# A change to a kernel

A Trainium2 kernel in raw Bass. Each change is traced through the code before it is run; then its result is given, and at the end why.

## The inputs

The reference program's inputs, by name, type and shape:

~~~text
L0_attn_x: float32 [8, 512, 128]
L0_attn_proj_mat: float32 [8, 128]
L0_attn_Wq: float32 [128, 128]
L0_attn_bq: float32 [128]
L0_attn_Wk: float32 [128, 128]
L0_attn_bk: float32 [128]
L0_attn_Wv: float32 [128, 128]
L0_attn_bv: float32 [128]
L0_attn_Wo: float32 [128, 128]
L0_attn_bo: float32 [128]
L0_ffn_W1: float32 [8, 128, 512]
L0_ffn_b1: float32 [8, 512]
L0_ffn_W2: float32 [8, 512, 128]
L0_ffn_b2: float32 [8, 128]
L0_ffn_Wr: float32 [128, 8]
L0_ffn_br: float32 [8]
~~~

## The kernel

This version passes the check below. Parts that the changes do not touch are left out, as marked.

~~~python
import math
from contextlib import ExitStack
import concourse.bass as bass
from concourse import mybir
F32 = mybir.dt.float32
U32 = mybir.dt.uint32
BF16 = mybir.dt.bfloat16
F16 = mybir.dt.float16
ALU = mybir.AluOpType
ACT = mybir.ActivationFunctionType
AX = mybir.AxisListType
P = 128
BATCH, LEN = 8, 512
LT = LEN // P
TILES = BATCH * LT
HEADS, DH = 16, 8
HG = 4
G = HEADS // HG
PADH = P // G
FEAT = 128
SPL = 3
PADW = PADH + DH
STK = SPL * SPL * DH
EXP, HID, HT = 8, 512, 4
UC = 1024
UNITS = 2 * HG * G * LEN // UC
HALF = UNITS // 2
# ... lines 28 to 34 stand in the diff
MAGIC = 12582912.0
TWO_PI = 6.2831850051879883
EPS = 1e-5
KV_SCALE = 1.0 / FEAT
MAGIC_LAST = 0.5 - 1.0 / 256
TOPK = 2
ROWS = BATCH * LEN
REGION = ROWS + P
XW = P + 3
N_TILES = 72
UNROLL = 8
RING_X = UNROLL
QUAD = UNROLL // 2
# ... lines 48 to 51 left out
W_RING = 4
EARLY_TILES = 40
EARLY_BATCHES = 6
BIAS_E = EXP // 2
# ... lines 56 to 61 left out
def build(nc, x, proj, Wq, bq, Wk, bk, Wv, bv, Wo, bo, W1, b1, W2, b2, Wr, br,
          c_ident, c_negi, c_mask, c_iota, c_base, c_tile, c_tri, c_tok, c_pad, out):
    parts_dram = nc.dram_tensor("parts_dram", [BATCH, 2, SPL, P, LEN], BF16).ap()
# ... lines 65 to 69 left out
    with ctx:
        def sb(name, shape, dt=F32):
            return ctx.enter_context(nc.sbuf_tensor(name, shape, dt))
        def sem(name):
            return ctx.enter_context(nc.semaphore(name))
        ident = sb("ident", [P, P])
# ... lines 76 to 93 left out
        wr_s = sb("wr_s", [P, EXP])
        br_bc = sb("br_bc", [P, EXP])
        iota = sb("iota", [P, EXP])
# ... lines 97 to 102 stand in the diff
        pad_rows = sb("pad_rows", [P, XW])
        rows_s = sb("rows_s", [P, LT, XW])
        ends_u = sb("ends_u", [P, EXP], U32)
# ... lines 106 to 161 left out
        assert free_at[0] >= BATCH * TOPK * LEN
        tflat = qk_f[:, :, :].rearrange("p s n -> p (s n)")
        table_at = [0]
# ... lines 165 to 177 stand in the diff
        mv_f = take(BATCH * LT * 2).rearrange("p (r t n) -> p r t n", r=BATCH, t=LT)
        rstd_f = take(BATCH * LT).rearrange("p (r t) -> p r t", r=BATCH)
        shift_f = take(BATCH * LT).rearrange("p (r t) -> p r t", r=BATCH)
        ang = ctx.enter_context(nc.psum_tensor("ang", [P, 3, UC], F32))
        misc = ctx.enter_context(nc.psum_tensor("misc", [P, 2, 512], F32))
        banks = [ang[:, i // 2, (i % 2) * 512:(i % 2) * 512 + 512] for i in range(6)] + \
                [misc[:, i, :] for i in range(2)]
# ... lines 185 to 187 left out
        s = {n: sem(n) for n in (
            "k_in", "qv_in", "bias_in", "proj_in", "negi_in", "late_in", "wload", "xload", "xin_in", "v_zero", "consts",
            "raw_T", "raw_ev", "pad_ok", "setup", "sel_0", "sel_ok", "sel_mm", "sel_ev",
            "angles", "rounded", "reduced", "sines", "sq_v", "sq_p",
            "xT_mm", "xT_ev", "q_mm", "q_ev", "k_mm", "k_ev", "v_mm", "v_ev", "split", "parts_out",
# ... lines 193 to 200 stand in the diff
            "held",
        )}
        stk_in = [[sem(f"stk_in{side}{g}") for g in range(HG)] for side in range(2)]
# ... lines 204 to 207 left out
        def wait(eng, name, per, b, off):
            sm = s[name] if isinstance(name, str) else name
            if isinstance(b, int):
                if per * b + off > 0:
                    eng.wait_ge(sm, per * b + off)
            else:
                eng.wait_ge(sm, b * per + off)
# ... lines 215 to 223 left out
                eng.wait_ge(s["xb_p"], n + 1 - on_dve)
        def back(i, r, n):
            return (i, r - n) if r >= n else (i - 1, r - n + UNROLL)
# ... lines 227 to 232 stand in the diff
            last = N_TILES // UNROLL
            for i in range(last + 1):
                steps(i, i == 0, i == last)
        def entries(engine, table, i, most):
            cols = table[0:1, i * UNROLL:(i + 1) * UNROLL] if isinstance(i, int) \
                else table[0:1, bass.ds(i * UNROLL, UNROLL)]
            return nc.values_load_multi_w_load_instructions(cols, engines=[engine], min_val=0, max_val=most)[1]
# ... lines 240 to 242 left out
        def split(eng, b, side):
# ... lines 244 to 247 left out
            eng.tensor_tensor(f, f, p[:, 0, :], ALU.subtract).then_inc(s["split"], 1)
            hold(eng, "split", 6, b, n + 1)
            eng.tensor_copy(p[:, 1, :], f).then_inc(s["split"], 1)
            wait(eng, "split", 6, b, n + 2)
            eng.tensor_tensor(p[:, 2, :], f, p[:, 1, :], ALU.subtract).then_inc(s["split"], 1)
        def add_bo(eng, b):
# ... lines 254 to 256 left out
            eng.tensor_tensor(xb, xb, over(bo_bc[:, :].unsqueeze(1), [P, LT, P]), ALU.add).then_inc(s["bo_ok"], 1)
        @block.sync
        def _(sp):
            sp.dma_start(w_raw[:, 0, :], Wk).then_inc(s["k_in"], 16)
            sp.dma_start(w_raw[:, 1, :], Wq).then_inc(s["qv_in"], 16)
            sp.dma_start(pr[:, 0, :], proj.unsqueeze(0).broadcast_to([SPL * SPL, DH, FEAT])).then_inc(s["proj_in"], 16)
# ... lines 263 to 266 left out
            ):
                sp.dma_start(dst, src).then_inc(s["late_in"], 16)
            def stack(b):
                def write(side):
                    hold(sp, "split", 6, b, 3 * side + 3)
                    dst = parts_dram[b, side].rearrange("i r n -> r i n")
                    sp.dma_start(dst, parts[:, side, :, :]).then_inc(s["parts_out"], 16)
                    hold(sp, "parts_out", 32, b, 16 * side + 16)
                def read(side, hg):
                    hold(sp, "angles", UNITS, b, HALF * side + 2 * hg + 2 - UNITS)
                    rows = parts_dram[b, side].rearrange("i (d h) n -> (i d) (h n)", d=DH)
                    src = rows[:, hg * G * LEN:(hg + 1) * G * LEN]
                    for j in range(SPL):
                        sp.dma_start(stk[j * SPL * DH:(j + 1) * SPL * DH, side, hg, :, :].rearrange("p g n -> p (g n)"),
                                     src).then_inc(stk_in[side][hg], 16)
# ... lines 282 to 291 left out
            for t in range(BATCH):
                sp.dma_start(x_all[:, t * LT:(t + 1) * LT, :], x_rows[t]).then_inc(s["xload"], 16)
            sp.dma_start(wr_s[:, :], Wr).then_inc(s["wload"], 16)
# ... lines 295 to 300 stand in the diff
            for q in range(LT):
                sp.dma_start(rows_s[q * P // LT:(q + 1) * P // LT, :, P:P + 2], own[q]).then_inc(s["wload"], 16)
            def load_second(lo, hi):
                for x_e in range(lo, hi):
                    sp.dma_start(experts[:, x_e, AT_W2:AT_B2].rearrange("p (j d) -> p j d", j=HT),
                                 W2[x_e].rearrange("(j p) d -> p j d", p=P)).then_inc(s["w2_in"], 16)
            def load_first(lo, hi):
                sp.dma_start(experts[:, lo:hi, 0:HID], W1[lo:hi].rearrange("e d h -> d e h")).then_inc(s["w1_in"], 16)
            for b in range(1, BATCH - 1):
# ... lines 310 to 315 left out
                if b == 3:
                    sp.dma_start(experts[:, :, AT_B2:AT_B1], b2.unsqueeze(0).broadcast_to([P, EXP, P]))\
                        .then_inc(s["b2_in"], 16)
            stack(BATCH - 1)
            sp.dma_start(routed_dram[EXP * REGION:EXP * REGION + P, :], pad_rows[:, :]).then_inc(s["pads_in"], 16)
            sp.wait_ge(s["tab_ok"], 2)
            rows = entries(mybir.EngineType.SP, tab_row, 0, (EXP + 1) * REGION - P)
            sp.wait_ge(s["scattered"], 16 * TOPK * LT * EARLY_BATCHES)
# ... lines 324 to 332 left out
            for i in range(1, N_TILES // UNROLL):
                if i == EARLY_TILES // UNROLL:
                    sp.wait_ge(s["pads_at"], 1)
                    ends = nc.values_load_multi_w_load_instructions(
# ... lines 337 to 342 left out
                rows = entries(mybir.EngineType.SP, tab_row, i, (EXP + 1) * REGION - P)
# ... lines 344 to 356 left out
        def _(pe):
# ... lines 358 to 361 left out
            def x_T(b, *free):
# ... lines 363 to 365 left out
                for t in range(LT):
                    mm = pe.transpose(misc[:, 0, t * P:(t + 1) * P], x_in[:, t, :], ident[:, :])
# ... lines 368 to 373 left out
            def v_product(b, bank, *free):
                wait(pe, *free)
                for t in range(LT):
                    mm = pe.matmul(misc[:, bank, t * P:(t + 1) * P], xT[:, t * P:(t + 1) * P], wT[:, 2, :],
# ... lines 378 to 381 left out
            for i in (1, 2):
                mm = pe.transpose(raw_bank[1][:, (i - 1) * P:i * P], w_raw[:, i, :], ident[:, :])
# ... lines 384 to 429 left out
            def reduce_turns(b, ph, u):
                wait(pe, "rounded", UNITS, b, u + 1)
                for t in range(2):
                    mm = pe.matmul(ang[:, slot(ph, u), t * 512:(t + 1) * 512], negi[:, :],
                                   turns[:, u % 2, t * 512:(t + 1) * 512], start=False, stop=True,
                                   skip_group_check=True)
# ... lines 436 to 439 left out
            def kv_product(b, u, *free):
# ... lines 441 to 445 left out
                for t in range(2):
                    for g in range(G):
                        at = (t * G + g) * FEAT
                        mm = pe.matmul(misc[32 * g:32 * g + 32, 0, 0:2 * FEAT].rearrange("p (a m) -> p a m", a=2),
# ... lines 450 to 452 left out
                                       skip_group_check=True)
                mm.then_inc(s["kvT_mm"], 1)
            def kv_turn(b):
# ... lines 456 to 459 left out
                for t in range(LT):
                    mm = pe.matmul(o[:, P:2 * P], minus_2[:, :], dense(v_pad[:, t, :, :]),
# ... lines 462 to 467 left out
            def out_product(b, hg, a, *free):
# ... lines 469 to 473 left out
                if hg == 0 and a == 0:
                    wait(pe, "kv_ev", 1, b, 1)
                    wait(pe, *free)
                for g in range(G):
                    mm = pe.matmul(misc[32 * g:32 * g + 32, 1, :], kv_pad[:, a, g, hg * PADH:(hg + 1) * PADH],
                                   feats[:, 2 * hg + g // 2, a, (g % 2) * LEN:(g % 2 + 1) * LEN],
                                   start=(hg == 0 and a == 0), stop=(hg == HG - 1 and a == 1),
                                   skip_group_check=True)
                if a == 1:
                    mm.then_inc(s["out_mm"], 1)
            def wo_product(b):
                wait(pe, "out_ev", 1, b, 1)
                for t in range(LT):
                    mm = pe.matmul(misc[:, 1, t * P:(t + 1) * P], outT[:, t * P:(t + 1) * P], woT[:, :],
                                   start=True, stop=True)
                mm.then_inc(s["wo_mm"], 1)
            def rows_T(b, *free):
                wait(pe, "xn_ok", 1, b, 1)
                wait(pe, *free)
                for t in range(LT):
                    mm = pe.transpose(misc[:, 1, t * P:(t + 1) * P], rows_s[:, t, 0:P], ident[:, :])
                mm.then_inc(s["xr_mm"], 1)
            def logits(b, *free):
                wait(pe, "xr_ev", 1, b, 1)
                wait(pe, *free)
                for t in range(LT):
                    mm = pe.matmul(misc[:, 1, t * EXP:(t + 1) * EXP], xr_T[:, t * P:(t + 1) * P], wr_s[:, :],
                                   start=True, stop=True)
                mm.then_inc(s["lg_mm"], 1)
            def ranks(b, *free):
                wait(pe, "picked", 1, b, 1)
                wait(pe, *free)
                o = misc[:, 1, :]
                n = LT * EXP
                pe.matmul(o[:, 0:n], tri[:, :], picks[:, :], start=True, stop=False, skip_group_check=True)
                for t in range(1, LT):
                    pe.matmul(o[:, t * EXP:n], ones_b[:, :], picks[:, 0:n - t * EXP],
                              start=False, stop=False, skip_group_check=True)
                for t in range(LT):
# ... lines 513 to 518 stand in the diff
                wait(pe, *free)
                for x_e in range(h * BIAS_E, (h + 1) * BIAS_E):
                    at = (x_e % BIAS_E) * P
                    for j in range(HT):
                        b1_col = b1_s[:, x_e * HT + j:x_e * HT + j + 1]
                        mm = pe.matmul(misc[32 * j:32 * j + 32, 0, at:at + P], b1_col.broadcast_to([P, 32]),
                                       experts[:, x_e, AT_W2 + j * P:AT_W2 + (j + 1) * P],
                                       start=True, stop=True, skip_group_check=True)
                mm.then_inc(s["bp_mm"], 1)
            def bias_final(h, *free):
                pe.wait_ge(s["bp_ev"], h + 1)
                wait(pe, *free)
                pe.matmul(misc[:, 1, :], part_32[:, :].broadcast_to([P, P]), bias_part[h], start=True, stop=True)\
                    .then_inc(s["b2_mm"], 1)
            def body(b, ph):
                first = isinstance(b, int) and b == 0
                last = isinstance(b, int) and b == BATCH - 1
                for u in range(UNITS):
# ... lines 537 to 541 left out
                    if last and u == 0:
                        bias_partial(0, "v_ev", 1, b, 1)
                    if u == 1 and not last:
# ... lines 545 to 553 left out
                    if last and u in (6, 7):
                        bias_final(u - 6, *(("y_ok", 1, b, 0) if u == 6 else ("b2_ok", 1, 0, 1)))
                    if last and u == 2:
                        bias_partial(1, "bp_ev", 1, 0, 1)
                    for step in (k for k, at in enumerate(KV_LAST if last else KV_STEP) if at == u):
                        kv_product(b, step, *(("raw_ev", 1, b, 3) if first else ("bp_ev", 1, 0, 2) if last
# ... lines 560 to 562 left out
                    if u == 6 and not last:
                        project(0, 1, b + 1, *(("v_ev", 1, b, 1) if first else ("y_ok", 1, b, 0)))
                    if u == 7 and not last:
# ... lines 566 to 571 stand in the diff
                        kv_turn(b)
                        if not first:
                            ranks(b - 1, "lg_ok", 1, b, 0)
                    if u == 13:
                        out_product(b, 0, 0, *(("q_ev", 1, b, 2) if first else ("based", 1, b, 0)))
# ... lines 577 to 580 left out
                    if u == 15:
                        out_product(b, 1, 1)
                        if not last:
# ... lines 584 to 591 left out
            def x_turn(i, r):
# ... lines 593 to 596 left out
                pe.transpose(xT_bank[r % 2][:, 0:P], xg[:, r % RING_X, 0:P], ident[:, :]).then_inc(s["xT_t"], 1)
            def first_layer(i, r):
# ... lines 599 to 603 left out
                for j in range(HT):
                    mm = pe.matmul(h_bank[r % 2][:, j * P:(j + 1) * P], w_now[:, r % W_RING, j * P:(j + 1) * P],
                                   xgT[:, r % 2, :], start=True, stop=True)
                mm.then_inc(s["h_t"], 1)
            def second_layer(i, r):
                wait(pe, "h_e", UNROLL, i, r + 1)
                wait(pe, "y_e", UNROLL, i, r - 1)
                for j in range(HT):
                    mm = pe.matmul(y_bank[r % 2][:, 0:P], hidT[:, r % 2, j * P:(j + 1) * P],
                                   w_now[:, r % W_RING, AT_W2 + j * P:AT_W2 + (j + 1) * P],
                                   start=(j == 0), stop=(j == HT - 1))
                mm.then_inc(s["y_t"], 1)
            def steps(i, head, tail):
                for r in range(UNROLL):
# ... lines 618 to 622 left out
                    if n == 11:
                        rows_T(e - 1, "y_ok", 1, e, 0)
                    if n == 14:
# ... lines 626 to 631 stand in the diff
                                         and i == N_TILES // UNROLL - 1):
                        x_turn(i, r + 2)
            reduce_turns(e, e % RING, -1)
# ... lines 635 to 640 left out
            tile_steps(steps)
        @block.scalar
        def _(act):
            def out_evac(b):
# ... lines 645 to 647 left out
                act.activation(outT[:, :], misc[:, 1, :], ACT.Identity, bias=c_sum[:, :]).then_inc(s["out_ev"], 1)
            def proj_evac(b, side, bank):
                wait(act, "kq"[side] + "_mm", 1, b, 1)
                wait(act, "split", 6, b, 3 * side - 3)
                wait(act, "parts_out", 32, b, 16 * side - 16)
                act.activation(parts[:, side, 0, :], misc[:, bank, :], ACT.Identity,
                               bias=bqk_t[:, side:side + 1], scale=TURN)
                act.activation(qk_f[:, side, :], misc[:, bank, :], ACT.Identity,
                               bias=bqk_t[:, side:side + 1], scale=TURN).then_inc(s["kq"[side] + "_ev"], 1)
# ... lines 657 to 666 left out
            def rows_evac(b):
                wait(act, "xr_mm", 1, b, 1)
                act.activation(xr_T[:, :], misc[:, 1, :], ACT.Copy).then_inc(s["xr_ev"], 1)
# ... lines 670 to 674 left out
            def normalize(b):
                wait(act, "ln_shift", 1, b, 1)
                wait(act, "scattered", 16 * TOPK * LT, b, 0)
                for t in range(LT):
                    ins = act.activation(rows_s[:, t, 0:P], y[:, t, :], ACT.Identity,
                                         bias=shift[:, t:t + 1], scale=rstd[:, t:t + 1])
# ... lines 681 to 694 left out
            for half in range(2):
                at = slice(half * LEN // 2, (half + 1) * LEN // 2)
                act.activation(stk[:, 0, 0, :, at], sel_out[0:STK, :, at], ACT.Copy).then_inc(s["sel_ev"], 1)
            def body(b, ph):
                first = isinstance(b, int) and b == 0
                last = isinstance(b, int) and b == BATCH - 1
# ... lines 701 to 765 left out
        def _(dve):
# ... lines 767 to 800 left out
            def chain(ins):
                n_set[0] += 1
                ins.then_inc(s["setup"], 1)
                dve.wait_ge(s["setup"], n_set[0])
# ... lines 805 to 859 left out
            def statistics(b):
                wait(dve, "y_ok", 1, b, 1)
                for t in range(LT):
                    ins = dve.bn_stats(stats[:, t, :], y[:, t, :])
                ins.then_inc(s["ln_stat"], 1)
            def moments(b):
                hold(dve, "ln_stat", 1, b, 1)
                for t in range(LT):
                    ins = dve.bn_aggr(mv[:, t, :], stats[:, t, :])
# ... lines 869 to 872 left out
                                  over(br_bc[:, :].unsqueeze(1), tile8), ALU.add).then_inc(s["lg_ok"], 1)
            def largest(b):
                hold(dve, "lg_ok", 1, b, 1)
                for t in range(LT):
                    ins = dve.max(top8[:, t, :], lg[:, t, :])
                ins.then_inc(s["top_ok"], 1)
            def which(b):
                hold(dve, "top_ok", 1, b, 1)
                for t in range(LT):
                    ins = dve.max_index(idx8[:, t, :], top8[:, t, :], lg[:, t, :])
                ins.then_inc(s["idx_ok"], 1)
            n_picks = LT * EXP
            def take_ranks(b):
                wait(dve, "rk_mm", 1, b, 1)
                wait(dve, "based", 1, b, 0)
                dve.tensor_tensor(slot_m[:, :, :], misc[:, 1, 0:n_picks].rearrange("p (t e) -> p t e", e=EXP),
                                  over(base[:, :].unsqueeze(1), tile8), ALU.add).then_inc(s["slot_ok"], 1)
            def move_base(b):
                wait(dve, "slot_ok", 1, b, 1)
                dve.tensor_tensor(base[:, :], misc[:, 1, n_picks:n_picks + EXP], base[:, :], ALU.add)\
                    .then_inc(s["based"], 1)
            def slot_numbers(b):
                wait(dve, "slotk_ok", 1, b, 1)
                with nc.allow_low_precision(reason="one whole number among zeros, kept exactly"):
                    dve.tensor_reduce(slots[:, :, :], slot_k[:, :, :, :], AX.X, ALU.add).then_inc(s["slots_ok"], 1)
            def residual(b):
                wait(dve, "wo_mm", 1, b, 1)
                dve.wait_ge(s["bo_ok"], BATCH)
                dve.wait_ge(s["wload"], 16 * N_WLOADS)
                xb = x_all[:, b * LT:(b + 1) * LT, :] if isinstance(b, int) else x_all[:, bass.ds(b * LT, LT), :]
                dve.tensor_tensor(y[:, :, :], misc[:, 1, :].rearrange("p (t d) -> p t d", t=LT), xb, ALU.add)\
                    .then_inc(s["y_ok"], 1)
            def wo_evac():
                dve.wait_ge(s["raw_T"], 3)
                b1_T = misc[:, 0, P:P + EXP * HT]
                dve.tensor_copy(b1_s[:, :], b1_T)
                dve.tensor_scalar(experts[:, :, AT_B1:WROW], b1_T.rearrange("p (e j) -> p e j", e=EXP), -1.0, None,
                                  ALU.mult).then_inc(s["b1_ok"], 1)
                dve.tensor_copy(woT[:, :], misc[:, 0, 0:P]).then_inc(s["raw_ev"], 1)
            def bias_add(h):
                dve.wait_ge(s["b2_mm"], h + 1)
                dve.wait_ge(s["b2_in"], 16)
                b2_h = experts[:, h * BIAS_E:(h + 1) * BIAS_E, AT_B2:AT_B1]
                dve.tensor_tensor(b2_h, misc[:, 1, :].rearrange("p (e d) -> p e d", e=BIAS_E), b2_h, ALU.add)\
                    .then_inc(s["b2_ok"], 1)
            n_rt = [0]
            def rchain(ins):
# ... lines 920 to 970 stand in the diff
            def body(b, ph):
                first = isinstance(b, int) and b == 0
                last = isinstance(b, int) and b == BATCH - 1
                for u in range(UNITS):
                    for step, piece in (() if first else BEFORE_ROUND):
                        if u == step:
                            piece(b - 1)
                    for step, piece in (LAST_ROUND if last else ()):
                        if u == step:
                            piece(u - LAST_ROUND[0][0])
# ... lines 981 to 983 left out
                    for step, piece in (() if first else AFTER_ROUND):
                        if u == step:
                            piece(b - 1)
                    if u == 14:
                        c_evac(b)
                    if not (first and u < 2):
                        square(b, u - 2)
# ... lines 991 to 996 stand in the diff
                        late_setup()
                        dve.wait_ge(s["v_zero"], 2)
# ... lines 999 to 1006 left out
                    if u == 15 and not last:
                        v_evac(b + 1, 0)
            sequences(body)
            e = BATCH
            square(e, -2)
# ... lines 1012 to 1018 stand in the diff
                dve.tensor_copy(xgT[:, r % 2, :], xT_bank[r % 2][:, 0:P]).then_inc(s["xT_e"], 1)
            def relu(i, r):
                wait(dve, "h_t", UNROLL, i, r + 1)
                wait(dve, "y_t", UNROLL, i, r - 1)
                cube = [P, HT, P]
                dve.tensor_tensor(hidT[:, r % 2, :].rearrange("p (j n) -> p j n", j=HT),
                                  h_bank[r % 2].rearrange("p (j n) -> p j n", j=HT),
                                  over(w_now[:, r % W_RING, AT_B1:WROW].unsqueeze(2), cube), ALU.max)\
                    .then_inc(s["h_e"], 1)
            def targets(i, q):
                at = slice(q * QUAD, (q + 1) * QUAD)
                now = 2 * QUAD * i + q * QUAD
                cols = (lambda v: v[:, now:now + QUAD].unsqueeze(2)) if isinstance(now, int) \
                    else (lambda v: v[:, bass.ds(now, QUAD)].unsqueeze(2))
# ... lines 1033 to 1035 left out
                dve.tensor_tensor(first_pick[:, at, :], xg[:, at, P:P + 1], cols(e_w), ALU.is_equal)
                dve.scalar_tensor_tensor(out=spare[:, at, :], in0=xg[:, at, P:P + 1], scalar=0.0, in1=cols(spare_f),
                                         op0=ALU.is_lt, op1=ALU.mult).then_inc(s["pick1"], 1)
                wait(dve, "pick1", TOPK, i, q + 1)
                dve.scalar_tensor_tensor(out=gap[:, at, :], in0=first_pick[:, at, :], scalar=-0.5,
                                         in1=xg[:, at, P + 2:XW], op0=ALU.add, op1=ALU.mult).then_inc(s["gap_ok"], 1)
                wait(dve, "gap_ok", TOPK, i, q + 1)
                dve.scalar_tensor_tensor(out=first_pick[:, at, :], in0=first_pick[:, at, :], scalar=-float(ROWS),
# ... lines 1044 to 1048 left out
            def output(i, r):
                wait(dve, "y_t", UNROLL, i, r + 1)
                wait(dve, "xbg_ok", UNROLL, i, r + 1)
# ... lines 1052 to 1061 left out
            def steps(i, head, tail):
# ... lines 1063 to 1089 left out
            for n in range(BATCH):
                dve.wait_ge(y_in_sem[n], 32)
                dve.tensor_tensor(y_back[:, n, 0, :, :], y_back[:, n, 0, :, :], y_back[:, n, 1, :, :], ALU.add)\
                    .then_inc(s["sum2"], 1)
                dve.wait_ge(s["sum2"], n + 1)
                for t in range(LT):
                    ins = dve.bn_stats(stats_f[:, n, t, :], y_back[:, n, 0, t, :])
                ins.then_inc(s["fin_stat"], 1)
                dve.wait_ge(s["fin_stat"], n + 1)
                for t in range(LT):
                    ins = dve.bn_aggr(mv_f[:, n, t, :], stats_f[:, n, t, :])
                ins.then_inc(s["fin_aggr"], 1)
        @block.gpsimd
        def _(pool):
            pool.memset(v_pad[:, :, :, :], 0.0).then_inc(s["v_zero"], 1)
            pool.memset(kv_pad[:, :, :, :], 0.0).then_inc(s["v_zero"], 1)
            def square(b, u):
# ... lines 1107 to 1110 left out
                pool.tensor_tensor(f, f, f, ALU.mult).then_inc(s["sq_p"], 1)
            def rsqrt(per, n, base):
                wait(pool, "ln_aggr", per, n, base + 1)
                pool.tensor_tensor(rstd[:, :], mv[:, :, 1], eps_t[:, :], ALU.add).then_inc(s["ln_eps"], 1)
                wait(pool, "ln_eps", per, n, base + 1)
                pool.tensor_tensor(shift[:, :], zero_t[:, :], mv[:, :, 0], ALU.subtract)
# ... lines 1117 to 1169 stand in the diff
                for u in range(UNITS):
                    if not (first and u < 2):
# ... lines 1172 to 1180 stand in the diff
                        add_bo(pool, u - 9)
                    if b == 1 and u == 0:
                        add_bo(pool, BATCH - 1)
# ... lines 1184 to 1189 left out
            def chosen(b):
# ... lines 1191 to 1193 left out
                for k in range(TOPK):
                    ins = pool.tensor_tensor(hot[:, k, :, :], over(iota[:, :].unsqueeze(1), tile8),
                                             over(pick_no[:, :, k:k + 1], tile8), ALU.subtract)
                ins.then_inc(s["off_ok"], 1)
# ... lines 1198 to 1200 left out
                pool.tensor_tensor(picks[:, :], hot[:, 0, :, :].rearrange("p t e -> p (t e)"),
                                   hot[:, 1, :, :].rearrange("p t e -> p (t e)"), ALU.add).then_inc(s["picked"], 1)
                pool.tensor_tensor(rows_s[:, :, P + 2:XW], top8[:, :, 0:1], top8[:, :, 1:2], ALU.subtract)
                pool.tensor_copy(rows_s[:, :, P:P + 1], pick_no[:, :, 0:1])
                pool.tensor_scalar(rows_s[:, :, P + 1:P + 2], rows_s[:, :, P + 1:P + 2], float(LEN), None, ALU.add)\
                    .then_inc(s["meta"], 1)
            def slots_of_picks(b):
                wait(pool, "slot_ok", 1, b, 1)
                for k in range(TOPK):
                    ins = pool.tensor_tensor(slot_k[:, k, :, :], hot[:, k, :, :], slot_m[:, :, :], ALU.mult)
                ins.then_inc(s["slotk_ok"], 1)
            def send_rows(b, k, tiles=range(LT)):
                hold(pool, "slots_ok", 1, b, 1)
                hold(pool, "meta", 1, b, 1)
                for t in tiles:
                    pool.indirect_dma_start(routed_dram, bass.IndirectOffsetOnAxis(slots[:, k, t:t + 1], 0),
                                            rows_s[:, t, :], None).then_inc(s["scattered"], 16)
# ... lines 1218 to 1226 left out
            def steps(i, head, tail):
# ... lines 1228 to 1289 left out
~~~

## The check

Each version is built for the chip and then run in the instruction-level simulator with its race detector on. The run must end, and the outputs must be finite and agree with the reference within bounds. A version can fail by a data race, a semaphore race, a deadlock, NaN or inf, wrong values, a read of memory that it has not written, or a refusal by the build. The simulator fills memory that was never written with NaN and refuses most reads of bytes that still belong to an earlier tile.

## Change 1, to the kernel above

~~~diff
--- before.py
+++ after.py
@@ -28,7 +28,7 @@
 RING = 3
 KV_STEP = [4, 5, 6, 7, 8, 9, 10, 11]
 KV_LAST = [5, 5, 6, 7, 8, 9, 10, 11]
-N_WLOADS = 12
+N_WLOADS = 13
 N_SETUP = 8
 POOL_SQ = (1, 3, 4, 6, 8, 10, 12)
 TURN = 1.0 / (2.0 * math.pi * math.sqrt(DH))
@@ -97,6 +97,7 @@
         base = sb("base", [P, EXP])
         base_0 = sb("base_0", [P, EXP])
         tile_no = sb("tile_no", [P, N_TILES])
+        tile_col = sb("tile_col", [P, 1])
         tri = sb("tri", [P, P], F16)
         ones_b = sb("ones_b", [P, P], F16)
         part_32 = sb("part_32", [P, 1])
@@ -165,13 +166,14 @@
         def cut(n):
             table_at[0] += n
             return tflat[:, table_at[0] - n:table_at[0]]
-        ended = cut(EARLY_TILES * EXP).rearrange("p (i e) -> p i e", i=EARLY_TILES)
-        tiles_f = cut(8 * EXP).rearrange("p (k e) -> p k e", k=8)
-        e_f, start_f, row_f = (cut(EARLY_TILES) for _ in range(3))
+        tiles_f = cut(12 * EXP).rearrange("p (k e) -> p k e", k=12)
+        used = cut(EXP + 1)
+        cols = cut(6)
         e_w, spare_f = (cut(N_TILES) for _ in range(2))
-        tree = cut(EARLY_TILES * 4).rearrange("p (i k) -> p i k", i=EARLY_TILES)
         tab_row, tab_e = (cut(N_TILES).bitcast(U32) for _ in range(2))
-        cnt, full, cum_a, cum_b, used, whole, gain, first_at = (tiles_f[:, k, :] for k in range(8))
+        ones_e, floor_at, ceil_at, cnt, full, cum, ended, gone, whole, late, late_cum, gain = \
+            (tiles_f[:, k, :] for k in range(12))
+        e_col, start_col, from_col, at_col, row_col, spare_col = (cols[:, k:k + 1] for k in range(6))
         bias_part = (xT[:, :], x_in[:, :, :].rearrange("p t d -> p (t d)"))
         y_back = fflat[:, 0:BATCH * TOPK * LEN].rearrange("p (r k t d) -> p r k t d", r=BATCH, k=TOPK, t=LT)
         stats_f = take(BATCH * LT * 6).rearrange("p (r t n) -> p r t n", r=BATCH, t=LT)
@@ -193,8 +195,8 @@
             "kvT_mm", "kvT_ev", "kv_mm", "kv_ev", "c_mm", "c_ev", "out_mm", "out_ev", "wo_mm",
             "y_ok", "bo_ok", "ln_stat", "ln_aggr", "ln_eps", "ln_pow", "ln_shift", "xn_ok", "xr_mm", "xr_ev",
             "lg_mm", "lg_ok", "top_ok", "idx_ok", "no_ok", "off_ok", "hot_ok", "picked", "meta", "rk_mm", "slot_ok", "based",
-            "slotk_ok", "slots_ok", "scattered", "pads_at", "pads_in", "rt", "tab_ok",
-            "et", "et_half", "w1_in", "w2_in", "b1_in", "b2_in", "b1_mm", "b1_ok", "bp_mm", "bp_ev", "b2_mm", "b2_ok", "gap_ok", "gate_ok", "xbg_ok",
+            "slotk_ok", "slots_ok", "scattered", "pads_at", "pads_in", "rt", "cols_ok", "cols_mm", "tab_ok",
+            "w1_in", "w2_in", "b1_in", "b2_in", "b1_mm", "b1_ok", "bp_mm", "bp_ev", "b2_mm", "b2_ok", "gap_ok", "gate_ok", "xbg_ok",
             "xT_t", "xT_e", "h_t", "h_e", "y_t", "y_e", "w_ok", "xb_v", "xb_p", "pick1", "pick2", "y_at_ok",
             "sum2", "fin_stat", "fin_aggr", "fin_eps", "fin_rstd", "fin_shift", "stored",
             "fin_ok",
@@ -227,6 +229,7 @@
         def dense(pads):
             return pads.rearrange("p n (a w) -> p n a w", a=HG)[:, :, :, 0:DH]
         tile8 = [P, LT, EXP]
+        late_n = N_TILES - EARLY_TILES
         def over(v, shape):
             return v.broadcast_to(shape)
         def tile_steps(steps):
@@ -295,6 +298,7 @@
             sp.dma_start(br_bc[:, :], br.partition_broadcast(P)).then_inc(s["wload"], 16)
             for dst, src in ((iota[:, :], c_iota.partition_broadcast(P)), (base[:, :], c_base.partition_broadcast(P)),
                              (base_0[:, :], c_base.partition_broadcast(P)), (tile_no[:, :], c_tile.partition_broadcast(P)),
+                             (tile_col[0:N_TILES, :], c_tile.unsqueeze(1)),
                              (tri[:, :], c_tri), (pad_rows[:, :], c_pad)):
                 sp.dma_start(dst, src).then_inc(s["wload"], 16)
             own = c_tok.rearrange("(q t) s c -> s q t c", t=LT)
@@ -513,6 +517,14 @@
                     mm = pe.matmul(o[:, n:n + EXP], ones_b[:, :], picks[:, t * EXP:(t + 1) * EXP],
                                    start=False, stop=(t == LT - 1), skip_group_check=True)
                 mm.then_inc(s["rk_mm"], 1)
+            def table_turn(k, n, o, *free):
+                pe.wait_ge(s["cols_ok"], k + 1)
+                if free:
+                    wait(pe, *free)
+                for i, col in enumerate((e_col, row_col)):
+                    mm = pe.matmul(o[:, P + i * P:P + i * P + n], col[0:n, :].broadcast_to([n, P]), ident[0:n, 0:n],
+                                   start=True, stop=True, skip_group_check=True)
+                mm.then_inc(s["cols_mm"], 1)
             def bias_partial(h, *free):
                 pe.wait_ge(s["w2_in"], 16 * EXP)
                 pe.wait_ge(s["b1_ok"], 1)
@@ -566,6 +578,8 @@
                         project(1, 1, b + 1, "k_ev", 1, b, 2)
                     if u == 8 and not first:
                         rows_T(b - 1, *(("b2_ok", 1, 0, 2) if last else ("q_ev", 1, b, 2)))
+                    if last and u == 9:
+                        table_turn(0, EARLY_TILES, misc[:, 1, :], "xr_ev", 1, b, 0)
                     if u == 9 and not first:
                         logits(b - 1, "xr_ev", 1, b, 0)
                     if u == 12:
@@ -626,6 +640,8 @@
                         logits(e - 1, "xr_ev", 1, e, 0)
                     if n == 22:
                         ranks(e - 1, "lg_ok", 1, e, 0)
+                    if n == 30:
+                        table_turn(1, late_n, misc[:, 0, :])
                     if not (head and r < 1) and not (tail and r > 0):
                         second_layer(*back(i, r, 1))
                     if not tail and not (r >= UNROLL - 2 and isinstance(i, int)
@@ -920,51 +936,64 @@
                 n_rt[0] += 1
                 ins.then_inc(s["rt"], 1)
                 dve.wait_ge(s["rt"], n_rt[0])
-            late_n = N_TILES - EARLY_TILES
-            def counted(bias):
-                rchain(dve.tensor_tensor(cnt, base[:, :], base_0[:, :], ALU.subtract))
-                rchain(dve.tensor_scalar(cnt, cnt, 1.0 / P, bias, ALU.mult, ALU.add))
-                rchain(dve.tensor_scalar(whole, cnt, MAGIC, -MAGIC, ALU.add, ALU.add))
-            def summed(src, a, b):
-                for dst, prev, d in ((a, src, 1), (b, a, 2), (a, b, 4)):
-                    dve.tensor_copy(dst[:, 0:d], prev[:, 0:d])
-                    rchain(dve.tensor_tensor(dst[:, d:EXP], prev[:, d:EXP], prev[:, 0:EXP - d], ALU.add))
-            def ended_by(n, ends):
-                cube = [P, n, EXP]
-                rchain(dve.tensor_tensor(ended[:, 0:n, :], over(tile_no[:, 0:n].unsqueeze(2), cube),
-                                         over(ends.unsqueeze(1), cube), ALU.is_ge))
-            def begun(n, steps):
-                cube = [P, n, EXP]
-                rchain(dve.tensor_reduce(e_f[:, 0:n], ended[:, 0:n, :], AX.X, ALU.add))
-                rchain(dve.tensor_tensor(ended[:, 0:n, :], ended[:, 0:n, :], over(steps.unsqueeze(1), cube), ALU.mult))
-                rchain(dve.tensor_reduce(start_f[:, 0:n], ended[:, 0:n, :], AX.X, ALU.add))
+            def early_counts():
+                dve.wait_ge(s["split"], 6 * BATCH)
+                dve.wait_ge(s["based"], EARLY_BATCHES)
+                dve.memset(ones_e, 1.0)
+                dve.memset(used, 0.0)
+                dve.tensor_scalar(ceil_at, base_0[:, :], -1.0 / P, MAGIC_LAST, ALU.mult, ALU.add)
+                rchain(dve.tensor_scalar(floor_at, base_0[:, :], -1.0 / P, -MAGIC_LAST, ALU.mult, ALU.add))
+                rchain(dve.scalar_tensor_tensor(out=cnt, in0=base[:, :], scalar=1.0 / P, in1=floor_at,
+                                                op0=ALU.mult, op1=ALU.add))
+                rchain(dve.tensor_scalar(full, cnt, MAGIC, -MAGIC, ALU.add, ALU.add))
+                rchain(dve.tensor_tensor_scan(cum, ones_e, full, 0.0, ALU.mult, ALU.add))
+            def place(n, sums, steps):
+                rchain(dve.tensor_scalar(ended[0:n, :], sums[0:n, :], tile_col[0:n, :], None, ALU.is_le, ALU.add,
+                                         accum_out=e_col[0:n, :]))
+                rchain(dve.scalar_tensor_tensor(out=gone[0:n, :], in0=ended[0:n, :], scalar=1.0, in1=steps[0:n, :],
+                                                op0=ALU.mult, op1=ALU.mult, accum_out=start_col[0:n, :]))
+            def early_places():
+                n = EARLY_TILES
+                place(n, cum, full)
+                rchain(dve.tensor_scalar(at_col[0:n, :], start_col[0:n, :], tile_col[0:n, :], -float(P),
+                                         ALU.subtract, ALU.mult))
+                dve.scalar_tensor_tensor(out=row_col[0:n, :], in0=e_col[0:n, :], scalar=float(REGION),
+                                         in1=at_col[0:n, :], op0=ALU.mult, op1=ALU.add).then_inc(s["cols_ok"], 1)
+            def take_table(k, at, n, o):
+                dve.wait_ge(s["cols_mm"], k + 1)
+                e_row, rows = (o[:, P + i * P:P + i * P + n] for i in range(2))
+                dve.tensor_scalar(tab_row[:, at:at + n], rows, float(EXP * REGION), None, ALU.min)
+                dve.tensor_scalar(tab_e[:, at:at + n], e_row, float(EXP - 1), None, ALU.min)
+                dve.tensor_scalar(e_w[:, at:at + n], e_row, float(EXP - 1), None, ALU.min).then_inc(s["tab_ok"], 2)
+            def early_table():
+                dve.tensor_scalar(spare_f, tile_no[:, :], float(P), None, ALU.mult)
+                take_table(0, 0, EARLY_TILES, misc[:, 1, :])
+            def early_used():
+                rchain(dve.tensor_tensor(gone, full, cum, ALU.subtract))
+                rchain(dve.tensor_scalar(gone, gone, float(EARLY_TILES), 0.0, ALU.add, ALU.max))
+                rchain(dve.tensor_tensor(used[:, 0:EXP], gone, full, ALU.min))
             def late_counts():
-                dve.wait_ge(s["tab_ok"], 2)
                 dve.wait_ge(s["based"], BATCH)
                 dve.tensor_copy(ends_u[:, :], base[:, :]).then_inc(s["pads_at"], 1)
-                counted(MAGIC_LAST)
-                rchain(dve.tensor_tensor(full, whole, used, ALU.subtract))
-                dve.tensor_copy(gain[:, EXP - 1:EXP], whole[:, EXP - 1:EXP])
-                rchain(dve.tensor_tensor(gain[:, 0:EXP - 1], whole[:, 0:EXP - 1], used[:, 1:EXP], ALU.subtract))
-                summed(full, cum_a, cum_b)
-            def late_ends():
-                ended_by(late_n, cum_a)
-                rchain(dve.tensor_scalar(first_at, used, float(P), None, ALU.mult))
-            def late_starts():
-                begun(late_n, gain)
+                rchain(dve.scalar_tensor_tensor(out=cnt, in0=base[:, :], scalar=1.0 / P, in1=ceil_at,
+                                                op0=ALU.mult, op1=ALU.add))
+                rchain(dve.tensor_scalar(whole, cnt, MAGIC, -MAGIC, ALU.add, ALU.add))
+                dve.tensor_tensor(gain, whole, used[:, 1:EXP + 1], ALU.subtract)
+                rchain(dve.tensor_tensor(late, whole, used[:, 0:EXP], ALU.subtract))
+                rchain(dve.tensor_tensor_scan(late_cum, ones_e, late, 0.0, ALU.mult, ALU.add))
+            def late_places():
+                n = late_n
+                dve.wait_ge(s["cols_mm"], 1)
+                place(n, late_cum, gain)
+                dve.tensor_scalar(from_col[0:n, :], e_col[0:n, :], float(REGION), None, ALU.mult)
+                rchain(dve.scalar_tensor_tensor(out=at_col[0:n, :], in0=start_col[0:n, :], scalar=tile_col[0:n, :],
+                                                in1=used[0:n, 0:1], op0=ALU.subtract, op1=ALU.subtract))
+                dve.scalar_tensor_tensor(out=row_col[0:n, :], in0=at_col[0:n, :], scalar=-float(P),
+                                         in1=from_col[0:n, :], op0=ALU.mult, op1=ALU.add).then_inc(s["cols_ok"], 1)
             def late_table():
-                n = late_n
-                e_l, s_l, r_l, in_use = e_f[:, 0:n], start_f[:, 0:n], row_f[:, 0:n], ended[:, 0:n, 0]
-                rchain(dve.tensor_tensor(s_l, tile_no[:, 0:n], s_l, ALU.subtract))
-                rchain(dve.tensor_scalar(s_l, s_l, float(P), first_at[:, 0:1], ALU.mult, ALU.add))
-                rchain(dve.tensor_scalar(in_use, e_l, float(EXP), None, ALU.is_lt))
-                rchain(dve.tensor_tensor(s_l, s_l, in_use, ALU.mult))
-                rchain(dve.scalar_tensor_tensor(out=r_l, in0=e_l, scalar=float(REGION), in1=s_l,
-                                                op0=ALU.mult, op1=ALU.add))
-                rchain(dve.tensor_scalar(e_w[:, EARLY_TILES:N_TILES], e_l, float(EXP - 1), None, ALU.min))
-                dve.tensor_copy(tab_row[:, EARLY_TILES:N_TILES], r_l).then_inc(s["tab_ok"], 1)
-                dve.tensor_copy(tab_e[:, EARLY_TILES:N_TILES], e_w[:, EARLY_TILES:N_TILES]).then_inc(s["tab_ok"], 1)
+                take_table(1, EARLY_TILES, late_n, misc[:, 0, :])
             LAST_ROUND = ((7, bias_add), (8, bias_add))
+            EARLY_TABLE = ((5, early_counts), (7, early_places), (10, early_table))
             BEFORE_ROUND = ((6, moments), (10, take_logits), (13, move_base))
             AFTER_ROUND = ((5, residual), (10, largest))
             AFTER_SQUARE = ((5, statistics), (10, which), (12, take_ranks), (13, slot_numbers))
@@ -991,6 +1020,9 @@
                     for step, piece in (() if first else AFTER_SQUARE):
                         if u == step:
                             piece(b - 1)
+                    for step, piece in (EARLY_TABLE if last else ()):
+                        if u == step:
+                            piece()
                     if u == 1 and not last:
                         x_evac(b + 1)
                     if first and u == 1:
@@ -1012,7 +1044,7 @@
             square(e, -1)
             LAST_PIECES = ((1, residual), (2, statistics), (3, moments), (15, take_logits), (16, largest), (17, which),
                            (23, take_ranks), (24, move_base), (26, slot_numbers))
-            LATE_TABLE = ((27, late_counts), (29, late_ends), (31, late_starts), (32, late_table))
+            LATE_TABLE = ((7, early_used), (27, late_counts), (28, late_places), (31, late_table))
             def x_evac_tile(i, r):
                 wait(dve, "xT_t", UNROLL, i, r + 1)
                 wait(dve, "h_t", UNROLL, i, r - 1)
@@ -1117,53 +1149,6 @@
                 pool.tensor_tensor(rstd[:, :], rstd[:, :], half_t[:, :], ALU.pow).then_inc(s["ln_pow"], 1)
                 wait(pool, "ln_pow", per, n, base + 1)
                 pool.tensor_tensor(shift[:, :], shift[:, :], rstd[:, :], ALU.mult).then_inc(s["ln_shift"], 1)
-            n_et = [0]
-            def chain(ins):
-                n_et[0] += 1
-                ins.then_inc(s["et"], 1)
-                pool.wait_ge(s["et"], n_et[0])
-            def early_counts():
-                pool.wait_ge(s["split"], 6 * BATCH)
-                pool.wait_ge(s["based"], EARLY_BATCHES)
-                chain(pool.tensor_tensor(cnt, base[:, :], base_0[:, :], ALU.subtract))
-                chain(pool.tensor_scalar(cnt, cnt, 1.0 / P, -MAGIC_LAST, ALU.mult, ALU.add))
-                chain(pool.tensor_scalar(full, cnt, MAGIC, -MAGIC, ALU.add, ALU.add))
-            def early_sums():
-                for dst, prev, d in ((cum_a, full, 1), (cum_b, cum_a, 2), (cum_a, cum_b, 4)):
-                    pool.tensor_copy(dst[:, 0:d], prev[:, 0:d])
-                    chain(pool.tensor_tensor(dst[:, d:EXP], prev[:, d:EXP], prev[:, 0:EXP - d], ALU.add))
-            def early_ends():
-                n, cube = EARLY_TILES, [P, EARLY_TILES, EXP]
-                pool.tensor_scalar(used, cum_a, -float(n), 0.0, ALU.add, ALU.max)
-                chain(pool.tensor_tensor(ended[:, :, :], over(tile_no[:, 0:n].unsqueeze(2), cube),
-                                         over(cum_a.unsqueeze(1), cube), ALU.subtract))
-                chain(pool.tensor_scalar(ended[:, :, :], ended[:, :, :], 0.0, None, ALU.is_ge))
-                pool.tensor_tensor(used, full, used, ALU.subtract)
-                chain(pool.tensor_tensor(tree[:, :, 0:4], ended[:, :, 0:4], ended[:, :, 4:EXP], ALU.add))
-                chain(pool.tensor_tensor(ended[:, :, :], ended[:, :, :], over(full.unsqueeze(1), cube), ALU.mult))
-            def halved(dst):
-                pool.tensor_tensor(tree[:, :, 0:2], tree[:, :, 0:2], tree[:, :, 2:4], ALU.add)\
-                    .then_inc(s["et_half"], 1)
-                n_half[0] += 1
-                pool.wait_ge(s["et_half"], n_half[0])
-                chain(pool.tensor_tensor(dst.unsqueeze(2), tree[:, :, 0:1], tree[:, :, 1:2], ALU.add))
-            n_half = [0]
-            def early_starts():
-                halved(e_f)
-                pool.tensor_scalar(used, used, 0.0, None, ALU.max)
-                chain(pool.tensor_tensor(tree[:, :, 0:4], ended[:, :, 0:4], ended[:, :, 4:EXP], ALU.add))
-                halved(start_f)
-            def early_table():
-                n = EARLY_TILES
-                pool.tensor_scalar(row_f, e_f, float(REGION), None, ALU.mult)
-                pool.tensor_copy(e_w[:, 0:n], e_f)
-                pool.tensor_scalar(spare_f, tile_no[:, :], float(P), None, ALU.mult)
-                pool.tensor_copy(tab_e[:, 0:n], e_f)
-                chain(pool.tensor_tensor(start_f, tile_no[:, 0:n], start_f, ALU.subtract))
-                chain(pool.tensor_scalar(start_f, start_f, float(P), None, ALU.mult))
-                chain(pool.tensor_tensor(row_f, row_f, start_f, ALU.add))
-                pool.tensor_copy(tab_row[:, 0:n], row_f).then_inc(s["tab_ok"], 2)
-            EARLY_TABLE = ((5, early_counts), (6, early_sums), (8, early_ends), (9, early_starts), (10, early_table))
             def body(b, ph):
                 first = isinstance(b, int) and b == 0
                 last = isinstance(b, int) and b == BATCH - 1
@@ -1172,9 +1157,6 @@
                         square(b, u - 2)
                     if u == 6 and not first:
                         rsqrt(1, b - 1, 0)
-                    for step, piece in (EARLY_TABLE if last else ()):
-                        if u == step:
-                            piece()
                     if u in (7, 9) and not last:
                         split(pool, b + 1, (u - 7) // 2)
                     if first and u >= 11:
~~~

### Trace

1. Hunks in order.
 - `N_WLOADS` goes from 12 to 13.
 - New SBUF `tile_col [P,1]`.
 - The table carve-up inside `qk_f` is redone: twelve 8-wide slices, `used` 9 wide, six columns, four 72-wide rows.
 - Semaphores `et` and `et_half` go; `cols_ok` and `cols_mm` come.
 - `late_n` moves to outer scope.
 - One DMA loads `tile_col[0:72]`.
 - PE gains `table_turn`, called at u=9 of the last batch (misc bank 1) and at n=30 (misc bank 0).
 - DVE gets rewritten early and late table pieces, called at u=5, 7, 10 and n=7, 27, 28, 31.
 - Pool loses its early table.

2. Load count. `wr_s` 1, `br_bc` 1, the list formerly 6 and now 7, `own` 4: 2+7+4 = 13. `dve.wait_ge(s["wload"], 16 * N_WLOADS)` in `residual` therefore waits for 208, which is everything. DVE runs `residual(0)` in body 1, long before `early_places` in body 7 reads `tile_col`. Only partitions 0..71 are written; reads are `[0:40]` and `[0:32]`. No unwritten byte is touched.

3. Carve-up. 12*8 + 9 + 6 + 72*2 + 72*2 = 399 columns, against 952 before, so it still fits. Do these bytes still belong to `qk_f`'s last batch? `early_counts` opens with `dve.wait_ge(s["split"], 6 * BATCH)`, 48 increments, the last of all splits. The splits of batch 7 are issued in body 6, so the wait can be met. Every table write follows it on DVE.

4. Early arithmetic. `based >= 6` is met by `move_base(5)` at u=13 of body 6; `move_base(6)` comes at u=13 of body 7, after u=5 in DVE order. So `base` holds exactly six batches.
 - `cnt = base/128 - base_0/128 - 127/256`. With 130 rows: 130/128 - 127/256 = 133/256, rounding to 1. With 127 rows: 127/256, rounding to 0. It is a floor, and the values need about 17 bits, so nothing is lost.
 - The scan with `ones_e` under mult then `full` under add is the inclusive sum that three shifted adds gave.
 - `ones_e` is written unchained, but the chained `floor_at` follows it on the same queue before the scan.

5. `place(40, cum, full)`. Partition p gets `ended[p,e] = cum[e] <= p`, the old `tile >= cum`. `e_col` is its sum, and `start_col` is the sum of `ended*full`. With full = 5,5,... and tile 7: cum = 5,10,..., so e=1, start=5, at = (5-7)*-128 = 256, row = 4224+256. This agrees with the old `row_f`. The accumulator outputs lean on add being the sum along the row; the Trainium skill does not spell out the builder's operand for `scalar_tensor_tensor`, but it does describe an op with an accumulator output as a main instruction followed by an accumulator read. Each `place` call is chained through `rt` before its results are read. Every operand starts at partition 0, so no input quadrants differ.

6. `table_turn(0, 40, ...)`. lhsT is `col[0:40].broadcast_to([40,128])` and rhs is `ident[0:40,0:40]`, so out[m,j] = col[j] on all 128 partitions. K=40, N=40, fp32 into PSUM, columns 128..167 and 256..295. Each matmul has start=True and stop=True, and no accumulation group is open in bank 1 at u=9, so cleared bits cannot hurt: the Trainium skill's PSUM page says `first_mm` clears bits and not data. `take_table` reads the same column ranges. The rows are multiples of 128 below 2^17, so fp32 holds them exactly.

7. Who else uses bank 1 then? `rows_T(6)` at u=8 writes it and ACT reads it; the turn waits for `xr_ev >= 7`, which `rows_evac(6)` raises. The earlier `bias_add` reads end before `rows_T`, by `b2_ok >= 2`. `logits(6)` then writes columns 0..31. DVE at u=10 runs `take_logits`, whose evident wait on `lg_mm` lies in the left-out lines, and only afterwards `early_table`. So PE's logits have ended before the table read.

8. Can `ranks(6)` at u=12 write bank 1 while DVE still reads the table? `which(6)` precedes `early_table` in u=10, so `picked` alone does not order this. A second order exists: `reduce_turns` waits for `rounded`, and the closing call `reduce_turns(e, e % RING, -1)` shows it runs one unit behind. PE at u=12 thus needs the round of u=11, which DVE issues after `early_table`. The call and the increment are in left-out lines. DVE is a strict FIFO by the Trainium skill's tensor engine page, and its increment comes on completion. The bank is free, as far as the printed schedule shows.

9. Deadlock round the early turn? PE at u=9 waits for `cols_ok >= 1`, from DVE u=7. DVE by then needs `bias_final(0)` at PE u=6, the `angles` of u=7 and earlier products only. DVE u=10 needs `lg_mm` and `cols_mm` from PE u=9. None of these edges closes a cycle.

10. `early_used` at n=7: min(full, max(0, full-cum+40)). For full=10, cum=45: min(10,5)=5; the old form, 10-max(5,0), is also 5. `used[:,8]` stays 0, so `gain[7] = whole[7]`, as before.

11. Late table. `late_places` waits for `cols_mm >= 1` before overwriting the columns PE read. Row = e*4224 - 128*(start - tile - used0), the old formula. For e=8 the old code zeroed the offset; here tile minus all late tiles is at least 0, and `ALU.min` with `EXP * REGION` brings it to 33792. Both give the padding row. `tab_e` and `e_w` are capped at 7.

12. Late PSUM. The turn at n=30 writes misc bank 0. Its old readers are sequence evacuations; DVE's precede `late_places`, and PE's `out_product` already waited for `kv_ev`. Could bank 0 be one of `xT_bank`, `h_bank`, `y_bank`? Their definitions are left out. They need six banks, bank 1 of misc is busy with rows and logits at n=11..26, and `ang` has exactly six, so bank 0 looks spare. DVE n=28 depends on `based >= 8`, from PE `ranks` at n=22, then n=24; PE n=30 follows and DVE n=31 collects. No cycle.

13. `tab_ok` reaches 2, then 4, incremented on the last of three writes, so a wait for 3 or 4 is still satisfied after all the data. The removed DVE wait on `tab_ok` guarded Pool's writes, which are now DVE's own and chained by `rt`. `e_w` carries no DVE wait, yet `targets` needs gathered tiles that SP loads only after `tab_ok`. The Pool block leaves with its own `et` waits, and no printed line still uses them.

14. Forecast: no fault found. The riskiest new access is DVE's read of bank 1 in `early_table` beside `ranks`; `wait(pe, "rounded", UNITS, b, u + 1)` closes it. What doubt remains lies in the left-out bank list and the accumulate operands.

Verdict before the run: it passes the check (chance of passing: 82 in 100).

### Result

The version passed the check. It also gave the right result on a Trainium2 chip.

## Why change 1 passed

A near version failed with a data race:

~~~text
PsumBankConflict: PSUM bank conflict (core 0): DVE READ(misc) and the earlier PE WRITE(misc) both use PSUM bank 7, partitions 0-31, and nothing orders them: the earlier instruction is PE instruction #1905 and engine DVE is only synchronized with PE instructions through #1903.
Prior Instruction I-4355 :  PE Matmult out=[dt.float32@misc_set+768:[[1024, 128], [1, 40]]] in=[dt.float32@ident_set:[[128, 40], [1, 40]], dt.float32@qk_f_set+109:[[1024, 40], [0, 128]]] start_tensor_calc=True stop_tensor_calc=True tile_size=(64, 128) tile_position=(0, 0)  update:S[cols_mm]++1
[cut]
~~~

From that version to this one:

~~~diff
--- before.py
+++ after.py
@@ -518,6 +518,8 @@
                                    start=False, stop=(t == LT - 1), skip_group_check=True)
                 mm.then_inc(s["rk_mm"], 1)
-            def table_turn(k, n, o):
+            def table_turn(k, n, o, *free):
                 pe.wait_ge(s["cols_ok"], k + 1)
+                if free:
+                    wait(pe, *free)
                 for i, col in enumerate((e_col, row_col)):
                     mm = pe.matmul(o[:, P + i * P:P + i * P + n], col[0:n, :].broadcast_to([n, P]), ident[0:n, 0:n],
@@ -577,8 +579,8 @@
                     if u == 8 and not first:
                         rows_T(b - 1, *(("b2_ok", 1, 0, 2) if last else ("q_ev", 1, b, 2)))
+                    if last and u == 9:
+                        table_turn(0, EARLY_TILES, misc[:, 1, :], "xr_ev", 1, b, 0)
                     if u == 9 and not first:
                         logits(b - 1, "xr_ev", 1, b, 0)
-                    if last and u == 9:
-                        table_turn(0, EARLY_TILES, misc[:, 1, :])
                     if u == 12:
                         kv_turn(b)
~~~

The easiest break was PSUM bank 1 of `misc`, which the turn and the logits share. The passing body calls `table_turn(0, EARLY_TILES, misc[:, 1, :], "xr_ev", 1, b, 0)` before `logits(b - 1, "xr_ev", 1, b, 0)`. `lg_mm`, raised on the last logits matmul, then also covers both turn matmuls, because TensorE matmuls complete in program order (skill page). DVE's `take_logits` thus finds the bank quiet. The added `xr_ev >= 7` keeps the earlier turn off the bank until ACT's `rows_evac(6)` has read it.

The near version issued the turn after the logits. Its message names PE #1905, writing `misc_set+768`: 512 + 256, bank 1 at column 256. Its operand `qk_f_set+109` is `row_col` (96 + 9 + 4), so this is the turn's second matmul. DVE was synchronized only through #1903, likely the last logits matmul. The DVE read is likely `take_logits`, since `take_table` waits for `cols_mm`.

The deciding rule is in the message and the PSUM page: two engines may not use one bank and quadrant unordered, disjoint columns included. By that page the near version would also risk `PSUM_COLLISION` on a chip (not run).

The trace in hindsight. The forecast was right. Step 7 decided it: it gave the `xr_ev >= 7` guard and the order turn, logits, `take_logits`. It did not state that `take_logits` reading beside the turn's writes is the danger, and step 14 ranked `early_table` beside `ranks` as riskiest instead.

Step 12 is false in "bank 1 of misc is busy with rows and logits at n=11..26": the last bank 1 use is `move_base` at n=24; `slot_numbers` at 26 reads SBUF `slot_k`. Its conclusion is unaffected.

Steps 7, 8 and 12 rested on left-out lines: the `lg_mm` wait, the `reduce_turns` call and the bank lists. The pass leaves no fault there in the simulator, and settles the accumulator operands of step 5.

To carry over. When matmuls are added to a PSUM bank that another engine reads on an earlier group's semaphore, check either that they are issued before that group's increment and wait for the bank's previous reader, or that they come after it and wait for that group's reader, as `ranks` does with `lg_ok`. Disjoint columns do not help.
